# A change to a kernel

A Trainium2 kernel in raw Bass. Each change is traced through the code before it is run; then its result is given, and at the end why.

## The inputs

From the reference program:

~~~python
kernel_name = 'mk_gnn_resnorm_d4_gnn_r16_6ea98e'
~~~

The reference program's inputs, by name, type and shape:

~~~text
x: float32 [6250, 256]
src: int32 [100000]
dst: int32 [100000]
edge_weight: float32 [100000]
edge_weight1: float32 [100000, 1]
L0_gnn_W: float32 [512, 256]
L0_gnn_b: float32 [256]
L1_gnn_W1: float32 [256, 256]
L1_gnn_att_src1: float32 [4, 64]
L1_gnn_att_dst1: float32 [4, 64]
L1_gnn_b1: float32 [256]
L1_gnn_W2: float32 [256, 64]
L1_gnn_att_src2: float32 [1, 64]
L1_gnn_att_dst2: float32 [1, 64]
L1_gnn_b2: float32 [64]
L1_gnn_Wf: float32 [64, 256]
L1_gnn_bf: float32 [256]
L2_gnn_weight: float32 [256, 256]
L2_gnn_bias: float32 [256]
L3_gnn_W1: float32 [256, 256]
L3_gnn_b1: float32 [256]
L3_gnn_W2: float32 [256, 256]
L3_gnn_b2: float32 [256]
L3_gnn_W3: float32 [256, 256]
L3_gnn_b3: float32 [256]
L3_gnn_mw1: float32 [1, 8]
L3_gnn_mb1: float32 [8]
L3_gnn_mw2: float32 [8, 1]
L3_gnn_mb2: float32 [1]
~~~

## The kernel

This version passes the check below. Parts that the changes do not touch are left out, as marked.

~~~python
import itertools
import math
from collections import namedtuple
from contextlib import ExitStack, contextmanager
import numpy as np
import concourse.bass as bass
from concourse import mybir
P = 128
RING = 16
HALF = RING // 2
BUFS = 4
BATCH = 4
ONEHOTS = 8
AHEAD = 16
WITHIN = 2
COPIES = 4
GROUPS = 3
GROUP = 512
GROUP_TURNS = 12
STEPS = 4
# ... lines 21 to 26 stand in the diff
INT32 = mybir.dt.int32
ALU = mybir.AluOpType
ACT = mybir.ActivationFunctionType
AXX = mybir.AxisListType.X
ENGINES = mybir.ALL_ENGINES
def sizes(nodes, edges):
    tiles = math.ceil(edges / P / RING) * RING
    blocks = 2 * math.ceil((nodes + P) / P / 2)
    return tiles, blocks
class Graph:
    pass
def dense_sizes(g):
    g.turns = GROUPS * GROUP_TURNS + WITHIN
    g.first_dense = g.nodes - GROUPS * GROUP
    g.real_tiles = math.ceil(g.edges / P)
    g.rows = math.ceil(g.nodes / P)
    g.tail = g.tiles - g.tiles // RING * TAIL_BATCH
    g.untouched = math.ceil(g.first_dense / P) + 3
@contextmanager
def phase(nc, *names):
    sems = {n: nc.alloc_semaphore(name=f"{n}_{nc.next_id()}") for n in names}
    with nc.Block() as block:
        yield block, namedtuple("Semaphores", list(sems))(**sems)
    nc.clear_and_free_semaphores(list(sems.values()))
    nc.all_engine_barrier(sem_only=True)
@contextmanager
def entered_if(nc, flag):
    value = nc.values_load(flag[0:1, 0:1], engines=ENGINES, min_val=0, max_val=1,
# ... lines 55 to 59 left out
    def sbuf(name, shape, dtype=FP32):
        return stack.enter_context(nc.sbuf_tensor(f"{name}_{nc.next_id()}", shape, dtype))
    def psum(name, shape=(P, 512), dtype=FP32):
        return stack.enter_context(nc.psum_tensor(f"{name}_{nc.next_id()}", list(shape), dtype))
    return sbuf, psum
def aggregate(nc, g, table, features, weights, heads, first_pass, softmax=False):
    chunks = math.ceil(features / P)
    width = features // chunks
# ... lines 68 to 71 left out
    with ExitStack() as stack:
        sbuf, psum = tiles_of(stack, nc)
# ... lines 74 to 85 left out
        with phase(nc, "index_ready", "issued", "landed", "scaled", "onehot_ready", "summed", "added", "own",
# ... lines 87 to 89 left out
            def _(pool):
                with pool.Fori(0, loops) as i:
                    for k in range(RING):
                        if k % HALF == 0:
                            pool.wait_ge(s.index_ready, i * 2 + (k // HALF + 1))
                        if k % BATCH == 0:
# ... lines 96 to 99 left out
                            pool.sem_inc(s.issued, 1)
# ... lines 101 to 125 left out
            def _(pe):
                pe.sem_inc(s.summed, batches)
                with pe.Fori(0, loops) as i:
                    for k in range(RING):
# ... lines 130 to 138 left out
                        left = scaled_rows[:, k % ONEHOTS, :] if scaling else rows[:, k, :]
# ... lines 140 to 149 left out
            def _(dve):
# ... lines 151 to 177 left out
                def scale(i, batch):
# ... lines 179 to 189 left out
                    nc.vector.tensor_tensor(
                        scaled_rows[:, at:at + BATCH, :].rearrange("p i (h v) -> p i h v", h=heads),
                        rows[:, slots, 0:features].rearrange("p i (h v) -> p i h v", h=heads),
                        weight.unsqueeze(3).to_broadcast([P, BATCH, heads, share]), ALU.mult).then_inc(s.scaled, 1)
# ... lines 194 to 232 left out
class Normalised:
# ... lines 234 to 247 left out
    def dve_first(self, dve, s, j, b):
# ... lines 249 to 251 left out
        dve.sem_inc(s.issued, 1)
# ... lines 253 to 269 left out
def nodes_of(b, count=P):
# ... lines 271 to 277 left out
def copy_sums(block, act, s, j, b, runs, zeros):
# ... lines 279 to 281 left out
    here = block.g.acc[:, :, nodes_of(b)]
    block.nc.scalar.copy(block.sums[:], here).then_inc(s.sums_ready, 1)
    act.wait_ge(s.sums_ready, j + 1)
    act.sem_inc(s.landed, 1)
    block.nc.scalar.copy(here, zeros).then_inc(s.cleared, 1)
class ScaledBlock:
# ... lines 288 to 292 left out
        self.own_rows, self.left = sbuf("own_rows", [P, g.features]), sbuf("left", [P, 2, P])
# ... lines 294 to 312 left out
    def pe_first(self, pe, s, j, b, runs):
        matmul, identity = self.nc.tensor.matmul, self.g.identity[:]
# ... lines 315 to 332 left out
    def act_first(self, act, s, j, b, runs, zeros):
        act.wait_ge(s.turned, j + 2)
        act.wait_ge(s.multiplied, j + 1)
        self.nc.scalar.activation(self.left[:], by_chunk(self.turned), ACT.Relu).then_inc(s.left_ready, 1)
        self.nc.scalar.copy(self.g.acc[:, :, nodes_of(b)], zeros).then_inc(s.cleared, 1)
# ... lines 338 to 354 left out
class WeightedBlock:
# ... lines 356 to 362 left out
        self.sums, self.left = sbuf("sums", [P, 2, P]), sbuf("left", [P, 2, P])
# ... lines 364 to 384 left out
    def pe_first(self, pe, s, b, runs):
        matmul, to = self.nc.tensor.matmul, self.product[:, 0:self.g.features]
# ... lines 387 to 390 left out
        matmul(to, self.g.identity[:], x_of(self.g, b), start=False, stop=True).then_inc(s.multiplied, 1)
# ... lines 392 to 444 left out
class LastBlock:
# ... lines 446 to 456 left out
    def sync(self, sync, s, j, b, following):
# ... lines 458 to 460 left out
        count = min(P, max(0, self.g.nodes - b * P))
# ... lines 462 to 469 left out
    def pe_first(self, pe, s, j, b, runs):
        matmul, identity, to = self.nc.tensor.matmul, self.g.identity[:], self.product[:, 0:self.g.features]
# ... lines 472 to 503 left out
        sbuf, psum = tiles_of(stack, nc)
# ... lines 505 to 509 left out
        ends = kind(nc, g, sbuf, psum, **fields)
# ... lines 511 to 638 left out
    turns = {t: [t - WITHIN] for t in range(WITHIN, g.turns)}
# ... lines 640 to 645 left out
        for at, b in enumerate(these):
            turns[n * GROUP_TURNS + 1 + at * gap].append(b)
    final = list(range(free, g.untouched - 1, -1))
    for at, b in enumerate(final):
# ... lines 650 to 666 left out
        at, end, parts = n * STEPS, last_step(n) + 1, []
# ... lines 668 to 679 left out
        sbuf, psum = tiles_of(stack, nc)
# ... lines 681 to 689 left out
        ends = kind(nc, g, sbuf, psum, **fields)
# ... lines 691 to 875 left out
class AttentionBlock:
# ... lines 877 to 881 left out
        self.width = features // self.chunks
# ... lines 883 to 885 left out
        self.sums, self.left = sbuf("sums", [self.width, self.chunks, P]), sbuf("left", [self.width, self.chunks, P])
# ... lines 887 to 912 left out
    def pe_first(self, pe, s, b, runs):
        matmul, identity = self.nc.tensor.matmul, self.g.identity
# ... lines 915 to 949 left out
        to = self.own_scaled[:, self.features:self.features + 1] if self.folded else self.own_weight[:]
# ... lines 951 to 1045 left out
class SecondAttentionBlock(AttentionBlock):
# ... lines 1047 to 1066 left out
        to = self.product[:, 0:self.g.features]
# ... lines 1068 to 1078 left out
    def act_later(self, act, s, b):
        act.wait_ge(s.normal_ready, b + 1)
        act.sem_inc(s.landed, 1)
        self.nc.scalar.copy(x_of(self.g, b), self.normalised.normal[:]).then_inc(s.x_ready, 1)
# ... lines 1083 to 1086 left out
    def dve_late(self, dve, s, b):
# ... lines 1088 to 1090 left out
        dve.sem_inc(s.issued, 1)
# ... lines 1092 to 1094 left out
        dve.sem_inc(s.issued, 1)
# ... lines 1096 to 1098 left out
def attention_pass(nc, g, table, kind, inside, **fields):
    loops, batches, per_half = g.tiles // RING, RING // BATCH, HALF // BATCH
    with ExitStack() as stack:
        sbuf, psum = tiles_of(stack, nc)
        ends = kind(nc, g, sbuf, psum, own=table, **fields)
        features, heads, chunks, width = ends.features, ends.heads, ends.chunks, ends.width
# ... lines 1105 to 1125 left out
        with phase(nc, "index_ready", "issued", "landed", "onehot_ready", "summed", "added", "cleared", "scaled",
# ... lines 1127 to 1132 left out
            def _(pool):
                with pool.Fori(0, loops) as i:
                    for k in range(RING):
                        if k % HALF == 0:
                            pool.wait_ge(s.index_ready, i * 2 + (k // HALF + 1))
                        if k % BATCH == 0:
                            pool.wait_ge(s.summed, i * batches + (k // BATCH + 1))
                            pool.sem_inc(s.issued, 1)
# ... lines 1141 to 1145 left out
            def _(sync):
                def load_half(i, n):
# ... lines 1148 to 1155 left out
                    sync.dma_start(dst_row[:, h, :], g.dst_flat[0:1, bass.ds(i * (RING * P) + n * (HALF * P), HALF * P)]
                                   .to_broadcast([P, HALF * P])).then_inc(row_loaded[h], 16)
# ... lines 1158 to 1283 left out
            def _(dve):
# ... lines 1285 to 1313 left out
                def batch_of(i, batch):
# ... lines 1315 to 1322 left out
                    here = rows[:, slots, 0:features].rearrange("p i (h v) -> p i h v", h=heads)
                    nc.vector.tensor_tensor(here, here, weight_bank[:, batch, :, :].unsqueeze(3)
                                            .to_broadcast([P, BATCH, heads, share]), ALU.mult).then_inc(s.scaled, 1)
                def add(h, base, summed, before):
# ... lines 1327 to 1329 left out
                    here = g.acc[0:lanes, 0:chunks, window]
# ... lines 1331 to 1377 left out
def scatter_by_source(nc, g, support, spare, scratch, zeros, histogram, first_pass):
    with ExitStack() as stack:
        sbuf, psum = tiles_of(stack, nc)
        x_window = sbuf("x_window", [P, 2, g.features])
        source_row = sbuf("source_row", [P, 2, HALF, P], INT32)
# ... lines 1383 to 1388 left out
        index = sbuf("index", [P, 2, HALF], INT32)
# ... lines 1390 to 1412 stand in the diff
            def _(pool):
                if first_pass:
# ... lines 1415 to 1420 left out
                with pool.Fori(0, g.tiles // RING) as i:
                    for k in range(RING):
# ... lines 1423 to 1428 left out
                        pool.sem_inc(s.issued, 1)
# ... lines 1430 to 1438 left out
            def _(sync):
# ... lines 1440 to 1450 left out
                def tail(i):
                    if not first_pass:
                        return
                    piece = g.matrix.rearrange("(i p z) a -> p i (z a)", p=P, i=g.tiles // RING)[:, bass.ds(i, 1), :]
# ... lines 1455 to 1462 stand in the diff
                    for h in range(2):
# ... lines 1464 to 1468 left out
                        sync.dma_start(
                            source_row[:, h, :, :].rearrange("p k e -> p (k e)"),
                            g.source_flat[0:1, bass.ds((i * 2 + h) * (HALF * P), HALF * P)]
                            .to_broadcast([P, HALF * P])).then_inc(row_loaded[h], 16)
# ... lines 1473 to 1480 left out
                sync.dma_start(source_row[:, 0, :, :].rearrange("p k e -> p (k e)"),
                               g.source_flat[0:1, 0:HALF * P].to_broadcast([P, HALF * P])
                               ).then_inc(row_loaded[0], 16)
            @block.scalar
            def _(act):
                act.sem_inc(s.cross_copied, 2)
                act.sem_inc(s.rows_ready, 2)
                def copy_rows(i, k):
                    act.wait_ge(s.multiplied, i * RING + (RING + k + 1))
                    act.wait_ge(scattered[k % HALF], i * 32 + 16 * (k // HALF + 2))
                    nc.scalar.copy(rows[:, k % HALF, :], rows_bank[k % 2][:, 0:g.features]).then_inc(s.rows_ready, 1)
                with act.Fori(0, g.tiles // RING) as i:
                    for k in range(RING):
                        if k % HALF == 0:
                            nc.scalar.copy(values[:, k // HALF, :, :],
                                           g.edge_values[:, bass.ds(i * RING + k, HALF), :]
                                           ).then_inc(s.values_ready, 1)
                        act.wait_ge(s.crossed, i * RING + (BUFS + k + 1))
                        nc.scalar.copy(cross[:, k % BUFS, :], cross_bank[k % 2][:, 0:P]).then_inc(s.cross_copied, 1)
# ... lines 1500 to 1503 left out
            def _(pe):
                pe.sem_inc(s.crossed, BUFS)
                pe.sem_inc(s.multiplied, RING)
                def multiply(i, k):
                    if k % HALF == 0:
                        pe.wait_ge(x_loaded[k // HALF], i * 16 + 16)
                    pe.wait_ge(s.cross_copied, i * RING + (k + 3))
# ... lines 1511 to 1534 stand in the diff
                        pe.wait_ge(s.matrices, i * RING + (RING + k + 1))
# ... lines 1536 to 1538 left out
                        if k % HALF == 0:
                            pe.wait_ge(s.values_ready, i * 2 + (k // HALF + 1))
                            pe.wait_ge(s.counted, i * 2 + (k // HALF + 1))
                        nc.tensor.matmul(counts_bank[k // HALF][0:3, 0:P], values[:, k // HALF, k % HALF, :],
                                         onehots[:, b, :], start=(k % HALF == 0), stop=(k % HALF == HALF - 1)
# ... lines 1544 to 1551 stand in the diff
                if first_pass:
                    nc.vector.memset(histogram[:], 0.0).then_inc(s.counted, 2)
# ... lines 1554 to 1558 left out
                def index_half(i, h, ahead):
                    dve.wait_ge(row_loaded[h], i * 16 + 16 * (ahead + 1))
# ... lines 1561 to 1568 left out
                    here = bass.ds(i * RING + halves * HALF, HALF)
                    nc.vector.scalar_tensor_tensor(moved[:, h, :], repeats[:, h, :], 0.5, g.to_spare[:, here],
                                                   ALU.is_gt, ALU.mult).then_inc(s.own, 1)
# ... lines 1572 to 1574 left out
                    nc.vector.tensor_tensor(index[:, h, :], moved[:, h, :], g.source_float[:, here],
                                            ALU.add).then_inc(s.index_ready, 1)
# ... lines 1577 to 1623 stand in the diff
                        base = dve.value_load(g.half_base[0:1, bass.ds(i * 2 + (h + 1), 1)], min_val=0,
                                              max_val=(g.blocks - 1) * P)
                        for k in range(HALF):
                            b, tile = k % BUFS, bass.ds(i * RING + (h * HALF + k), 1)
                            if first_pass:
                                tail_step(i, h * HALF + k)
                            dve.wait_ge(s.crossed, i * RING + (h * HALF + k + 1))
                            nc.vector.tensor_scalar(onehots[:, b, :], g.iota[:], g.half_offset[:, tile], None,
                                                    ALU.is_equal)
                            nc.vector.tensor_scalar(same_source[:, b, :], source_row[:, h, k, :],
                                                    g.source_float[:, tile],
                                                    g.edge_values[:, tile, 0:1].rearrange("p a v -> p (a v)"),
                                                    ALU.is_equal, ALU.mult).then_inc(s.matrices, 1)
                        index_half(i, 1 - h, h)
                        window = bass.ds(base, P)
                        dve.wait_ge(s.crossed, i * RING + (BUFS + HALF * (h + 1)))
# ... lines 1640 to 1651 stand in the diff
            bounds_check=g.matrix.shape[0] - 1, oob_is_err=False).then_inc(g.matrix_written, 16)
def windows(nc, g, one_pass, first_always=True, before=None, after=None):
# ... lines 1654 to 1684 left out
def linker(engine, sem):
    count = [0]
    def link(instruction):
        count[0] += 1
        instruction.then_inc(sem, 1)
        engine.wait_ge(sem, count[0])
    link.count = count
# ... lines 1692 to 1700 left out
def set_up(nc, g, t, support, zeros):
    with ExitStack() as stack:
        sbuf, psum = tiles_of(stack, nc)
# ... lines 1704 to 1709 left out
        dst_float = sbuf("dst_float", [P, g.tiles])
# ... lines 1711 to 1715 left out
        gate = sbuf("gate", [P, g.tiles])
        mlp = sbuf("mlp", [P, 25])
        widest, uneven = sbuf("widest", [1, 1]), sbuf("uneven", [1, 1])
        parts = 2 * HALF // COPIES
        lead = sbuf("lead", [1, groups_after(g)])
        tail_tiles = g.tiles - g.tail
        tail_dst, later = sbuf("tail_dst", [P, tail_tiles]), sbuf("later", [P, tail_tiles])
        dense_tiles = g.real_tiles - g.turns * RING
        all_gathered = sbuf("all_gathered", [P, 1])
        full, outside = sbuf("full", [P, dense_tiles]), sbuf("outside", [P, 3])
# ... lines 1726 to 1729 left out
        with phase(nc, "loaded", "iota", "own", "relu", "added", "gated", "kept",
# ... lines 1731 to 1752 left out
            def _(act):
                act.wait_ge(s.loaded, 16 * 12)
                act.wait_ge(s.zeros_ready, 1)
                for n in range(COPIES):
                    flat = support[n].rearrange("n f -> (n f)")
# ... lines 1758 to 1781 left out
            def _(dve):
# ... lines 1783 to 1799 left out
                link(nc.vector.tensor_copy(g.source_float[:], g.source[:, 0:g.tiles + HALF]))
                nc.vector.tensor_scalar(g.to_spare[:], g.source_float[:], small[:, 3:4], -1.0,
# ... lines 1802 to 1804 left out
                link(nc.vector.tensor_tensor(
                    g.half_offset[:].rearrange("p (n k) -> p n k", k=HALF),
                    dst_float[:].rearrange("p (n k) -> p n k", k=HALF),
# ... lines 1808 to 1822 stand in the diff
                                             ALU.subtract))
                for n in range(1, GROUPS):
                    link(nc.vector.tensor_scalar(later[:], tail_dst[:], g.nodes - n * GROUP - 0.5,
                                                 float((g.rows * P + 1) * GROUP), ALU.is_lt, ALU.mult))
                    link(nc.vector.tensor_tensor(entry, entry, later[:], ALU.add))
                link(nc.vector.tensor_scalar(later[:], tail_dst[:], g.nodes - 0.5, SKIPPED, ALU.is_gt, ALU.mult))
                nc.vector.tensor_tensor(full[:, 0:dense_tiles - 1], base_all[:, first + 1:g.real_tiles],
                                        base_all[:, first:g.real_tiles - 1], ALU.is_equal)
# ... lines 1831 to 1865 left out
def degrees(nc, g, histogram, beside):
    with ExitStack() as stack:
        sbuf, psum = tiles_of(stack, nc)
        ones, one = sbuf("ones", [P, P]), sbuf("one", [P, 1])
# ... lines 1870 to 1875 left out
        after, totals = psum("after")[:, 0:g.blocks], psum("totals")[:, 0:g.blocks]
        with phase(nc, "own", "turned", "numbered", "counted", "rooted", "degree") as (block, s):
# ... lines 1878 to 1881 left out
            def _(pe):
# ... lines 1883 to 1888 left out
                nc.tensor.matmul(after, g.earlier[:], number[:], start=True, stop=True).then_inc(s.counted, 1)
# ... lines 1890 to 1921 left out
    first, op0, op1 = (g.reset, ALU.add, ALU.max) if largest else (g.keep, ALU.mult, ALU.add)
    row_first = g.reset_row if largest else g.keep_row
    with ExitStack() as stack:
        sbuf, psum = tiles_of(stack, nc)
        ends = sbuf("ends", [P, columns])
# ... lines 1927 to 1953 left out
def gather_logits(nc, g, table, heads, out):
    with ExitStack() as stack:
        sbuf, _ = tiles_of(stack, nc)
        rows = sbuf("rows", [P, RING, heads])
        index = sbuf("index", [P, RING], INT32)
        with phase(nc, "index_ready", "issued", "copied", "gathered0", "gathered1") as (block, s):
            gathered = [s.gathered0, s.gathered1]
            @block.gpsimd
            def _(pool):
                with pool.Fori(0, g.tiles // RING) as i:
                    for k in range(RING):
                        if k % HALF == 0:
                            pool.wait_ge(s.index_ready, i * 2 + (k // HALF + 1))
                            pool.sem_inc(s.issued, 1)
# ... lines 1968 to 1986 left out
def store_edges(nc, g, pairs):
    with phase(nc, "stored") as (block, s):
        @block.sync
        def _(sync):
            for dram, tile in pairs:
                sync.dma_start(dram, tile, allow_slow_non_contiguous=True).then_inc(s.stored, 16)
            sync.wait_ge(s.stored, 16 * len(pairs))
# ... lines 1994 to 2021 left out
        sbuf, psum = tiles_of(stack, nc)
# ... lines 2023 to 2058 left out
def attend(nc, g, table, logits, features, heads, segment, scratch, planes, kind, inside, clear, again, before, **fields):
# ... lines 2060 to 2089 left out
    with entered_if(nc, g.narrow_range):
        with ExitStack() as stack:
            sbuf, _ = tiles_of(stack, nc)
            own_bound = sbuf("own_bound", [P, g.blocks, heads])
            with phase(nc, "own", "exponents") as (block, s):
                @block.vector
                def _(dve):
                    link = linker(dve, s.own)
                    own, dst = g.alpha_self[:, :, 0:heads], g.self_logits[:, :, heads:2 * heads]
# ... lines 2099 to 2122 left out
def normalisers(nc, g, heads):
    banks, per_bank = 4, 4
    with ExitStack() as stack:
        _, psum = tiles_of(stack, nc)
        turned = [psum(f"turned{n}") for n in range(banks)]
        groups = [range(b, min(b + per_bank, g.blocks)) for b in range(0, g.blocks, per_bank)]
        with phase(nc, "turned", "added") as (block, s):
# ... lines 2130 to 2139 left out
            def _(dve):
                for n, group in enumerate(groups):
                    here = slice(group[0] * P, (group[-1] + 1) * P)
# ... lines 2143 to 2150 left out
        sbuf, psum = tiles_of(stack, nc)
# ... lines 2152 to 2209 left out
def lay_out_weights(nc, g, exponents, inverse, spare, heads, planes):
# ... lines 2211 to 2214 left out
    with ExitStack() as stack:
        sbuf, psum = tiles_of(stack, nc)
        by_tile = sbuf("by_tile", [rows, heads, groups, P])
# ... lines 2218 to 2253 left out
def combine(nc, g, spec):
    chunks = math.ceil(spec.features / P)
    width = spec.features // chunks
# ... lines 2257 to 2263 left out
    depth, ahead = ring_of(body)
    def nodes(i, j, count=1):
# ... lines 2266 to 2268 left out
    with ExitStack() as stack:
        sbuf, psum = tiles_of(stack, nc)
# ... lines 2271 to 2283 left out
        if turn:
            left = sbuf("left", [width, depth, chunks, P])
# ... lines 2286 to 2294 left out
        with phase(nc, "issued", "product_used", "added", "loaded0", "loaded1", "scaled", "copied", "turned", "summed", "left_ready",
# ... lines 2296 to 2452 left out
            def _(dve):
# ... lines 2454 to 2467 left out
                def add_own(i, j):
                    b = j % depth
                    if both:
                        wait_loaded(dve, i, j)
                        here = support_rows[:, j // group, j % group, :, :]
# ... lines 2473 to 2530 left out
                def statistics(i, j):
                    dve.wait_ge(s.added, i * body + (j + 1))
                    dve.sem_inc(s.issued, 1)
# ... lines 2534 to 2549 left out
def project(nc, g, spec):
# ... lines 2551 to 2555 left out
    depth, ahead = ring_of(body)
    further = min(ahead + 1, depth - 1)
    def nodes(i, j, count=1):
# ... lines 2559 to 2561 left out
    with ExitStack() as stack:
        sbuf, psum = tiles_of(stack, nc)
        if product_of:
            left = sbuf("left", [P, depth, chunks, P])
# ... lines 2566 to 2693 left out
def load(nc, *pairs):
    with phase(nc, "loaded") as (block, s):
        @block.sync
        def _(sync):
            for tile, dram in pairs:
                sync.dma_start(tile, dram, allow_slow_non_contiguous=True).then_inc(s.loaded, 16)
            sync.wait_ge(s.loaded, 16 * len(pairs))
# ... lines 2701 to 2704 left out
def load_weights(nc, pairs, factors):
    with ExitStack() as stack:
        sbuf, _ = tiles_of(stack, nc)
# ... lines 2708 to 2710 left out
        with phase(nc, "own", "loaded") as (block, s):
            @block.sync
            def _(sync):
# ... lines 2714 to 2721 left out
                sync.wait_ge(s.loaded, 16 * (3 * len(factors) + len(pairs)))
            @block.vector
            def _(dve):
                link = linker(dve, s.own)
                dve.wait_ge(s.loaded, 16 * (3 * len(factors) + len(pairs)))
# ... lines 2727 to 2739 left out
def build_program(nc, t, output):
    nodes, features, edges = t.nodes, t.x.shape[1], t.edges
    tiles, blocks = sizes(nodes, edges)
    g = Graph()
    g.nodes, g.edges, g.features, g.tiles, g.blocks = nodes, edges, features, tiles, blocks
    dense_sizes(g)
    padded, slots = blocks * P, tiles * P
    heads, hidden = t.L1_gnn_att_src1.shape
    def dram(name, shape):
        return nc.dram_tensor(name, shape, FP32, kind="Internal").ap()
# ... lines 2750 to 2755 stand in the diff
    logits1, logits2 = dram("gat_logits1", [padded, heads]), dram("gat_logits2", [padded, 1])
    norm1, norm2, norm3 = (dram(f"norm{n}", [padded, features]) for n in (1, 2, 3))
# ... lines 2758 to 2762 left out
    with ExitStack() as stack:
        sbuf, _ = tiles_of(stack, nc)
# ... lines 2765 to 2770 left out
        g.half_last_window = sbuf("half_last_window", [1, 1], INT32)
        g.half_offset = sbuf("half_offset", [P, tiles])
        edge_space = sbuf("edge_space", [P, 4 * tiles + 2 * HALF])
        g.source_float = edge_space[:, 0:tiles + HALF]
        g.to_spare = edge_space[:, tiles + HALF:2 * (tiles + HALF)]
        g.keep = edge_space[:, 2 * (tiles + HALF):3 * tiles + 2 * HALF]
# ... lines 2777 to 2787 stand in the diff
        g.identity = sbuf("identity", [P, P])
        g.x = sbuf("x", [P, blocks, features])
# ... lines 2790 to 2799 left out
        gate = g.edge_values[:, :, 1:2].rearrange("p i a -> p a i")
# ... lines 2801 to 2890 left out
        full, rest = nodes // P, nodes % P
# ... lines 2892 to 2917 left out
        for n, (w, b) in enumerate(((t.L3_gnn_W2, t.L3_gnn_b2), (t.L3_gnn_W3, t.L3_gnn_b3))):
            dense_pass(nc, g, gcn[n], gate, ScaledBlock, own=gcn[n], factor=w, bias=b, store=gcn[n + 1])
            again_if_uneven(nc, g, gcn[n], gate, lambda: None, lambda n=n, w=w, b=b: scaled_again(n, w, b))
        dense_pass(nc, g, gcn[2], gate, LastBlock, own=gcn[2], output=output)
        again_if_uneven(nc, g, gcn[2], gate, lambda: load(nc, (g.x[:], by_block(norm3))), last_again)
_PLAIN = ["L0_gnn_W", "L0_gnn_b", "L1_gnn_W1", "L1_gnn_att_src1", "L1_gnn_att_dst1", "L1_gnn_b1",
          "L1_gnn_W2", "L1_gnn_att_src2", "L1_gnn_att_dst2", "L1_gnn_b2", "L1_gnn_Wf", "L1_gnn_bf",
          "L2_gnn_weight", "L2_gnn_bias", "L3_gnn_W1", "L3_gnn_b1", "L3_gnn_W2", "L3_gnn_b2", "L3_gnn_W3",
          "L3_gnn_b3", "L3_gnn_mw1", "L3_gnn_mb1", "L3_gnn_mw2", "L3_gnn_mb2"]
# ... lines 2927 to 2937 stand in the diff
    before = np.concatenate([np.full(1, -1, dst.dtype), dst[:-1]])
    arrays = {n: np.ascontiguousarray(inputs[n]) for n in _PLAIN}
# ... lines 2940 to 2946 stand in the diff
    return arrays
def kernel(**inputs):
    import concourse.bacc as bacc
    from concourse.bass_utils import run_bass_kernel_spmd
    arrays = lay_out(inputs)
    nc = bacc.Bacc("TRN2", target_bir_lowering=False, num_devices=1)
    t = {n: nc.dram_tensor(f"in_{n}", a.shape, mybir.dt.from_np(a.dtype), kind="ExternalInput").ap()
         for n, a in arrays.items()}
    t.update(nodes=inputs["x"].shape[0], edges=inputs["src"].shape[0])
# ... lines 2956 to 2959 left out
~~~

## The check

Each version is built for the chip and then run in the instruction-level simulator with its race detector on. The run must end, and the outputs must be finite and agree with the reference within bounds. A version can fail by a data race, a semaphore race, a deadlock, NaN or inf, wrong values, a read of memory that it has not written, or a refusal by the build. The simulator fills memory that was never written with NaN and refuses most reads of bytes that still belong to an earlier tile.

## Change 1, to the kernel above

~~~diff
--- before.py
+++ after.py
@@ -21,6 +21,7 @@
 TAIL_BATCH = 4
 SKIPPED = float(2 ** 24)
 KEY = 2048.0
+TAIL_STEPS = 2 * TAIL_BATCH + 1
 BIG = 1e30
 WIDEST = 60.0
 FP32 = mybir.dt.float32
@@ -1390,23 +1391,19 @@
         cross = sbuf("cross", [P, BUFS, P])
         rows = sbuf("rows", [P, HALF, g.features])
         if first_pass:
-            width = TAIL_BATCH * P
+            width = (TAIL_BATCH + 2) * P
             tail_source, tail_dst = sbuf("tail_source", [P, width], INT32), sbuf("tail_dst", [P, width], INT32)
-            tail_row, tail_scrap = sbuf("tail_row", [P, width]), sbuf("tail_scrap", [P, TAIL_BATCH, P])
-            pairs = [(u, max(u - 1, 0), min(u + 2, TAIL_BATCH)) for u in range(-1, TAIL_BATCH + 1)]
-            ends = list(itertools.accumulate((to - at) * P for _, at, to in pairs))
-            places = {u: end - (to - at) * P for (u, at, to), end in zip(pairs, ends)}
-            equal = sbuf("equal", [P, ends[-1]])
-            again, ones = sbuf("again", [P, TAIL_BATCH]), sbuf("ones", [P, 1])
-            total_bank = psum("total_bank")
+            tail_row = sbuf("tail_row", [P, width])
+            tail_scrap = sbuf("tail_scrap", [P, 2, 3 * P])
+            totals, again = sbuf("totals", [P, TAIL_BATCH]), sbuf("again", [P, TAIL_BATCH])
+            gate_rows = psum("gate_rows", (P, 1024))
         cross_bank = [psum(f"cross_bank{n}") for n in range(2)]
         rows_bank = [psum(f"rows_bank{n}") for n in range(2)]
         counts_bank = [psum(f"counts_bank{n}") for n in range(2)]
         names = [f"scattered{k}" for k in range(HALF)]
         with phase(nc, "kept", "x_loaded0", "x_loaded1", "row_loaded0", "row_loaded1", "own", "index_ready",
                    "issued", "matrices", "crossed", "cross_copied", "multiplied", "rows_ready", "counted",
-                   "values_ready", "tail_loaded", "tail_keyed", "tail_own", "tail_again", "equal_ready", "tail_summed",
-                   "tail_copied", *names) as (block, s):
+                   "values_ready", "tail_loaded", "tail_keyed", "tail_own", "gates_ready", "gates_used", *names) as (block, s):
             scattered = s[-HALF:]
             x_loaded, row_loaded = [s.x_loaded0, s.x_loaded1], [s.row_loaded0, s.row_loaded1]
             @block.gpsimd
@@ -1455,8 +1452,8 @@
                     sync.dma_start(piece.rearrange("p i z -> p (i z)"), zeros[:, 0:piece.shape[2]]
                                    ).then_inc(g.matrix_zeroed, 16)
                     sync.wait_ge(s.tail_keyed, i + 1)
-                    for tile, flat in ((tail_source, g.source_flat), (tail_dst, g.dst_flat)):
-                        sync.dma_start(tile[:], flat[0:1, bass.ds(i * width + g.tail * P, width)]
+                    for tile, flat in ((tail_source, g.tail_source_flat), (tail_dst, g.tail_dst_flat)):
+                        sync.dma_start(tile[:], flat[0:1, bass.ds(i * (TAIL_BATCH * P), width)]
                                        .to_broadcast([P, width])).then_inc(s.tail_loaded, 16)
                 def loads(i):
                     tail(i)
@@ -1511,24 +1508,16 @@
                     pe.wait_ge(s.rows_ready, i * RING + (k + 1))
                     nc.tensor.matmul(rows_bank[k % 2][:, 0:g.features], cross[:, k % BUFS, :],
                                      x_window[:, k // HALF, :], start=True, stop=True).then_inc(s.multiplied, 1)
-                parts = [(u, v, False) for u, at, to in pairs for v in range(at, to)] if first_pass else []
-                parts += [(v - 1, v, True) for v in range(TAIL_BATCH)] if first_pass else []
-                first_at, per_tile = HALF + 1, 4
-                def tail_products(i, k):
-                    n = (k - first_at) * per_tile
-                    if k < first_at or n >= len(parts):
-                        return
+                def gate_row(i, n):
                     if n == 0:
-                        pe.wait_ge(s.equal_ready, i + 1)
-                        pe.wait_ge(s.tail_copied, i + 1)
-                    for at, (u, v, count) in list(enumerate(parts))[n:n + per_tile]:
-                        left = equal[:, places[u] + (v - max(u - 1, 0)) * P:][:, 0:P]
-                        right = ones[:] if count else g.tail_gate[:, bass.ds(i * TAIL_BATCH + (u + 1), 1)]
-                        to = TAIL_BATCH + v if count else v
-                        done = nc.tensor.matmul(total_bank[:, to:to + 1], left, right, start=at == 0,
-                                                stop=at == len(parts) - 1)
-                    if n + per_tile >= len(parts):
-                        done.then_inc(s.tail_summed, 1)
+                        pe.wait_ge(s.gates_used, i)
+                    gate = g.tail_gate[:, bass.ds(i * TAIL_BATCH + n, 1)].to_broadcast([P, P])
+                    done = nc.tensor.matmul(gate_rows[:, n * P:(n + 1) * P], gate, g.identity[:], start=True, stop=True)
+                    if n == TAIL_BATCH + 1:
+                        done.then_inc(s.gates_ready, 1)
+                if first_pass:
+                    for n in range(TAIL_BATCH + 2):
+                        gate_row(0, n)
                 with pe.Fori(0, g.tiles // RING) as i:
                     for k in range(RING):
                         b = k % BUFS
@@ -1544,8 +1533,8 @@
                                          ).then_inc(s.crossed, 1)
                         if k > 0:
                             multiply(i, k - 1)
-                        if first_pass:
-                            tail_products(i, k)
+                        if first_pass and HALF <= k < HALF + TAIL_BATCH + 2:
+                            gate_row(i + 1, k - HALF)
                     multiply(i, RING - 1)
             @block.vector
             def _(dve):
@@ -1577,47 +1566,43 @@
                 def tail_step(i, k):
                     here = bass.ds(i * TAIL_BATCH, TAIL_BATCH)
                     if k == 0:
-                        dve.wait_ge(s.tail_summed, i + 1)
-                        nc.vector.tensor_copy(g.matrix_value[:, here], total_bank[:, 0:TAIL_BATCH])
-                        dve.wait_ge(s.tail_again, i + 1)
-                        nc.vector.tensor_tensor(again[:], again[:], total_bank[:, TAIL_BATCH:2 * TAIL_BATCH], ALU.add
-                                                ).then_inc(s.tail_own, 1)
-                    if k == 1:
-                        dve.wait_ge(s.tail_own, i * 2 + 1)
-                        nc.vector.tensor_scalar(again[:], again[:], 0.5, SKIPPED, ALU.is_gt, ALU.mult
-                                                ).then_inc(s.tail_own, 1)
-                        if isinstance(i, int):
-                            return
                         dve.wait_ge(s.tail_loaded, i * 32 + 32)
                         nc.vector.scalar_tensor_tensor(tail_row[:], tail_source[:], KEY, tail_dst[:], ALU.mult, ALU.add
                                                        ).then_inc(s.tail_keyed, 1)
-                    if k == 2:
-                        dve.wait_ge(s.tail_own, i * 2 + 2)
-                        nc.vector.tensor_tensor(g.matrix_index[:, here], again[:], g.tail_entry[:, here], ALU.add
-                                                ).then_inc(s.tail_copied, 1)
-                        if isinstance(i, int):
-                            return
-                        dve.wait_ge(s.tail_keyed, i + 2)
-                    if 2 <= k < 2 + len(pairs):
-                        u, at, to = pairs[k - 2]
-                        key = g.tail_key[:, bass.ds(i * TAIL_BATCH + (u + 1), 1)]
-                        done = nc.vector.tensor_scalar(equal[:, places[u]:places[u] + (to - at) * P],
-                                                       tail_row[:, at * P:to * P], key, None, ALU.is_equal)
-                        if k == 1 + len(pairs):
-                            done.then_inc(s.equal_ready, 1)
-                    v = k - (HALF + 2)
+                    v = k - 2
                     if 0 <= v < TAIL_BATCH:
-                        key = g.tail_key[:, bass.ds(i * TAIL_BATCH + (v + 1), 1)]
-                        done = nc.vector.scalar_tensor_tensor(tail_scrap[:, v, :], tail_row[:, v * P:(v + 1) * P], key,
-                                                              g.earlier[:], ALU.is_equal, ALU.mult,
-                                                              accum_out=again[:, v:v + 1])
+                        if v == 0:
+                            dve.wait_ge(s.tail_keyed, i + 2)
+                            dve.wait_ge(s.gates_ready, i + 1)
+                        key = g.tail_key[:, bass.ds(i * TAIL_BATCH + v, 1)]
+                        done = nc.vector.scalar_tensor_tensor(
+                            tail_scrap[:, v % 2, :], tail_row[:, v * P:(v + 3) * P], key,
+                            gate_rows[:, v * P:(v + 3) * P], ALU.is_equal, ALU.mult, accum_out=totals[:, v:v + 1])
+                        done.then_inc(s.tail_own, 1)
                         if v == TAIL_BATCH - 1:
-                            done.then_inc(s.tail_again, 1)
+                            dve.wait_ge(s.tail_own, i * TAIL_STEPS + TAIL_BATCH)
+                            dve.sem_inc(s.gates_used, 1)
+                    if k == HALF - 2:
+                        nc.vector.tensor_copy(g.matrix_value[:, here], totals[:])
+                    v = k - HALF
+                    if 0 <= v < TAIL_BATCH:
+                        if v < 2:
+                            dve.wait_ge(s.tail_own, i * TAIL_STEPS + TAIL_BATCH)
+                        else:
+                            dve.wait_ge(s.tail_own, i * TAIL_STEPS + TAIL_BATCH + v - 1)
+                        key = g.tail_key[:, bass.ds(i * TAIL_BATCH + v, 1)]
+                        nc.vector.scalar_tensor_tensor(
+                            tail_scrap[:, v % 2, 0:2 * P], tail_row[:, v * P:(v + 2) * P], key, g.ahead[:], ALU.is_equal,
+                            ALU.mult, accum_out=again[:, v:v + 1]).then_inc(s.tail_own, 1)
+                    if k == HALF + TAIL_BATCH:
+                        dve.wait_ge(s.tail_own, i * TAIL_STEPS + 2 * TAIL_BATCH)
+                        nc.vector.tensor_scalar(again[:], again[:], 0.5, SKIPPED, ALU.is_gt, ALU.mult
+                                                ).then_inc(s.tail_own, 1)
+                    if k == HALF + TAIL_BATCH + 1:
+                        dve.wait_ge(s.tail_own, i * TAIL_STEPS + 2 * TAIL_BATCH + 1)
+                        nc.vector.tensor_tensor(g.matrix_index[:, here], again[:], g.tail_entry[:, here], ALU.add)
                 if first_pass:
                     dve.sem_inc(s.tail_keyed, 1)
-                    nc.vector.memset(ones[:], 1.0)
-                    nc.vector.memset(again[:], 0.0).then_inc(s.tail_again, 1)
-                    nc.vector.memset(total_bank[:, 0:2 * TAIL_BATCH], 0.0).then_inc(s.tail_summed, 1)
                 index_half(0, 0, 0)
                 with dve.Fori(0, g.tiles // RING) as i:
                     for h in range(2):
@@ -1640,12 +1625,9 @@
                         dve.wait_ge(s.counted, i * 2 + (h + 2))
                         nc.vector.tensor_tensor(histogram[:, window], histogram[:, window],
                                                 counts_bank[h][0:3, 0:P], ALU.add).then_inc(s.counted, 1)
-                if first_pass:
-                    for k in range(3):
-                        tail_step(g.tiles // RING, k)
 def write_matrix(nc, g, pool, first, count):
     for n in range(first, first + count):
-        at = g.turns * RING - g.tail + TAIL_BATCH + n
+        at = g.turns * RING - g.tail + n
         nc.gpsimd.indirect_dma_start(
             g.matrix, bass.IndirectOffsetOnAxis(ap=g.matrix_index[:, at:at + 1], axis=0),
             g.matrix_value[:, at:at + 1], None,
@@ -1808,15 +1790,14 @@
                     base_all[:].rearrange("p (n k) -> p n k", k=HALF)[:, :, 0:1].to_broadcast([P, groups, HALF]),
                     ALU.subtract))
                 nc.vector.tensor_copy(g.edge_values[:, :, 0], weight[:])
-                first, dense = g.turns * RING, slice(g.turns * RING, g.tiles)
-                entry = g.tail_entry[:, TAIL_BATCH:]
-                nc.vector.memset(g.tail_entry[:, 0:TAIL_BATCH], 0.0)
-                nc.vector.memset(g.tail_key[:], -1.0)
+                first = g.turns * RING
+                entry = g.tail_entry[:]
                 nc.vector.memset(g.tail_gate[:, tail_tiles + 1:], 0.0)
                 link(nc.vector.tensor_copy(tail_dst[:], dst_float[:, g.tail:]))
-                nc.vector.scalar_tensor_tensor(
-                    g.tail_key[:, first - g.tail + 1:tail_tiles + 1], g.source_float[:, dense], KEY,
-                    dst_float[:, dense], ALU.mult, ALU.add)
+                nc.vector.memset(g.ahead[:, 0:P], 1.0)
+                nc.vector.tensor_copy(g.ahead[:, P:], g.earlier[:])
+                nc.vector.scalar_tensor_tensor(g.tail_key[:], g.source_float[:, g.tail:g.tiles], KEY, tail_dst[:],
+                                               ALU.mult, ALU.add)
                 link(nc.vector.scalar_tensor_tensor(entry, g.source_float[:, g.tail:g.tiles], float(GROUP),
                                                     tail_dst[:], ALU.mult, ALU.add))
                 link(nc.vector.tensor_scalar(entry, entry, float(g.nodes - GROUP), None,
@@ -2750,6 +2731,7 @@
     g.half_offset_dram = dram("half_offset_dram", [P, tiles])
     g.half_base_float_dram = dram("half_base_float_dram", [1, tiles // HALF])
     g.source_flat, g.dst_flat, g.x_dram = t.src_flat, t.dst_flat, t.x
+    g.tail_source_flat, g.tail_dst_flat = t.src_tail, t.dst_tail
     support = [dram(f"support{n}", [padded + P, features]) for n in range(COPIES)]
     spare = dram("spare", [HALF, 2, P, P])
     rows1, rows2 = dram("gat_rows1", [padded, features + 2 * heads]), dram("gat_rows2", [padded, hidden + 2])
@@ -2777,11 +2759,12 @@
         g.reset = edge_space[:, 3 * tiles + 2 * HALF:]
         g.rows_space = edge_space[:, 0:3 * STEPS * features]
         g.earlier = sbuf("earlier", [P, P])
-        g.tail_key = sbuf("tail_key", [P, tiles - g.tail + 2])
-        g.tail_gate = sbuf("tail_gate", [P, tiles - g.tail + 2])
-        g.tail_entry = sbuf("tail_entry", [P, tiles - g.tail + TAIL_BATCH])
-        g.matrix_index = sbuf("matrix_index", [P, tiles - g.tail + TAIL_BATCH], INT32)
-        g.matrix_value = sbuf("matrix_value", [P, tiles - g.tail + TAIL_BATCH])
+        g.tail_key = sbuf("tail_key", [P, tiles - g.tail])
+        g.ahead = sbuf("ahead", [P, 2 * P])
+        g.tail_gate = sbuf("tail_gate", [P, tiles - g.tail + 2 + TAIL_BATCH])
+        g.tail_entry = sbuf("tail_entry", [P, tiles - g.tail])
+        g.matrix_index = sbuf("matrix_index", [P, tiles - g.tail], INT32)
+        g.matrix_value = sbuf("matrix_value", [P, tiles - g.tail])
         g.keep_row = sbuf("keep_row", [8, P])
         g.reset_row = sbuf("reset_row", [8, P])
         g.iota = sbuf("iota", [P, P])
@@ -2927,11 +2910,19 @@
 def lay_out(inputs):
     nodes, edges = inputs["x"].shape[0], inputs["src"].shape[0]
     tiles, blocks = sizes(nodes, edges)
+    g = Graph()
+    g.nodes, g.edges, g.tiles, g.blocks = nodes, edges, tiles, blocks
+    dense_sizes(g)
     def pad(a, value, front=0):
         a = np.asarray(a).reshape(-1)
         whole = np.full(tiles * P + front, value, a.dtype)
         whole[front:front + edges] = a
         return whole[:tiles * P]
+    def tail(a, value):
+        around = np.full((tiles - g.tail + 2) * P, value, a.dtype)
+        first = g.turns * RING
+        around[(first - g.tail + 1) * P:(tiles - g.tail + 1) * P] = a[first * P:]
+        return around.reshape(1, -1)
     def by_tile(a):
         return np.ascontiguousarray(a.reshape(tiles, P).T)
     src, dst = pad(inputs["src"], 0), pad(inputs["dst"], nodes)
@@ -2940,7 +2931,8 @@
     x = np.zeros((blocks * P, inputs["x"].shape[1]), np.float32)
     x[:nodes] = inputs["x"]
     dst_flat = np.concatenate([dst, np.full(2 * HALF * P, nodes, dst.dtype)])
-    arrays.update(x=x, src_flat=src.reshape(1, -1), dst_flat=dst_flat.reshape(1, -1), src_tile=by_tile(src), src_chunk=src.reshape(P, tiles), dst_tile=by_tile(dst),
+    arrays.update(x=x, src_flat=src.reshape(1, -1), dst_flat=dst_flat.reshape(1, -1), src_tail=tail(src, 0),
+                  dst_tail=tail(dst, nodes + 1), src_tile=by_tile(src), src_chunk=src.reshape(P, tiles), dst_tile=by_tile(dst),
                   dst_chunk=dst.reshape(P, tiles), before_chunk=before.reshape(P, tiles),
                   weight_tile=by_tile(pad(inputs["edge_weight"], 0)),
                   attr_tile=by_tile(pad(inputs["edge_weight1"], 0)))
~~~

### Trace

1. Hunks in order.
   - `TAIL_STEPS = 9`.
   - Buffers in `scatter_by_source`: width 4*128 becomes 6*128. `equal` and `ones` are dropped. `tail_scrap` is [P,2,384]. `totals` and `again` are [P,4]. PSUM `gate_rows` is (P,1024) fp32, 4 KiB, two banks.
   - Semaphores: `gates_ready` and `gates_used` replace five names.
   - Sync: loads come from `tail_source_flat`/`tail_dst_flat` at `i*512`, length 768.
   - PE: `gate_row(i, n)`, six before the loop and six per trip at k=8..13.
   - DVE: `tail_step` is rewritten and the epilogue dropped.
   - `write_matrix`: index shift of 4 removed.
   - `set_up`: tail_key, ahead and tail_entry are rebuilt.
   - `build_program`: tile sizes. `lay_out`: host arrays `src_tail`, `dst_tail`.

2. PSUM space. The scatter stack has cross_bank 2, rows_bank 2, counts_bank 2, and gate_rows at 4 KiB, which makes 8 banks of 2 KiB. That fits exactly, provided no outer PSUM tensor is alive; `build_program` shows `sbuf, _`. Each matmul writes `gate_rows[:, n*128:(n+1)*128]`: n=0..3 is bank 0, n=4,5 is bank 1. None crosses a bank boundary.

3. gate_row operands. Left is `g.tail_gate[:, ds(i*4+n,1)].to_broadcast([P,P])`, K=128, M=128, free step 0. Right is identity. out[m, j] = sum_k gate[k]*I[k,j] = gate[j], a row of gates on every partition. `start=True` clears has_written for the bank, but each matmul is a complete group that overwrites, so cleared neighbours keep their data. Is a stationary operand with step 0 legal? FWL allows column steps from -1,023 to 1,024, and fp32 gets no FWL, so step 0 is inside any stated range.

4. tail_gate indices. With T = tiles/16, tiles - tail = 4T. The width is 4T+2+4 = 4T+6. The last trip i=T-1 calls gate_row(T, n) with n up to 5: column 4T+5, the last one. In bounds. `memset(g.tail_gate[:, tail_tiles+1:], 0.0)` covers 4T+1..4T+5. Columns 0..4T are written by the gate code left out, whose target is unchanged by the diff: before, `u+1` for u=-1 read column 0, and column v+1 belonged to tile v. Those reads covered 0..4T+1, so the old writers had to cover 0..4T.

5. Gate semantics. For tile v of group i, the window is `tail_row[:, v*P:(v+3)*P]`. The row data begin one tile earlier: `around` has 4T+2 tiles and position 0 is the pad before tile 0. So window tiles v..v+2 are tail tiles v-1, v, v+1, and gate columns v..v+2 are those same tiles. The key is `tail_key[:, i*4+v]`, now without the +1 shift, and its array has 4T columns. These match.

6. Host array. `around[(first-g.tail+1)*P:(4T+1)*P] = a[first*P:]`. The right side has (tiles-first)*P elements and the left has (tiles-g.tail+1-first+g.tail-1)*P, the same, provided first >= g.tail. Is it? tail = tiles - 4T = 12T and first = 38*16 = 608, so this requires 12T <= 608 or T <= 50. The previous code sliced `tail_key[:, first-g.tail+1:...]` and wrote at `turns*RING - tail + 4 + n`, so it relied on the same condition. The arguments `src` and `dst` are 1-D of tiles*P from `pad`. The helper `tail` is called with the padded `src` and `dst`; `a.dtype` exists. The last load in trip T-1 is (T-1)*512+768 = (4T+2)*128, exactly the array length. In bounds.

7. Keys of tiles before `first`. Formerly -1, now real keys for tiles tail..first-1. The rows hold 0*2048 + nodes+1 there. A real edge of those tiles has key src*2048+dst with dst<nodes, so equality with 0*2048+nodes+1 needs dst=nodes+1-src*2048, and the sorted dst of those tiles does not take that value. No match occurs, so totals are 0. Their matrix entries are written only from n starting at `turns*RING - tail`, so they are unused.
   Could the padded row value nodes+1 affect the dense tiles? Pad edges in dense tiles have dst=nodes, key = nodes, not nodes+1. A match is impossible. Padding edges with dst=nodes still match each other as before, and `later` with SKIPPED handles `tail_dst > nodes-0.5`.

8. Exactness. KEY*src + dst with nodes=6250 is below 2^24, exact in fp32.

9. "again" semantics. `tail_row[:, v*P:(v+2)*P]` is tiles v-1 and v, and `g.ahead` is 1.0 for the first 128 and `earlier` for the second. Before, again was PE's equal[u=v-1] summed against ones, plus the DVE accum of tile v with `earlier`. Check the matmul: left = equal for u=v-1 in rows of tile v, out[m] = sum over partitions (edges of tile v-1) of equality with edge m of v. Same count: matches in the previous tile plus earlier ones in the same tile. Was `earlier` used with partition as own edge and column as other edge? Yes, identical to the old operand orientation. Agreed.

10. DVE timeline, trip i. k=0: wait tail_loaded i*32+32, write tail_row, tail_keyed -> i+2 (preset 1). Sync waits `tail_keyed >= i+1` before loading trip i: trip 0 passes on the preset, trip 1 needs 2, after the key op of trip 0. The overwrite of tail_source is ordered.
   But the key op of trip i+1 overwrites tail_row after trip i's readers on the same queue. The last readers increment tail_own to 9i+8; DVE waits for that at k=12. Closed.

11. tail_own counts per trip. v=0..3 accumulators: 4. again v=0..3: 4. tensor_scalar at k=12: 1. The total is 9 = TAIL_STEPS. The waits are i*9+4 at v=3, i*9+4 at k=8,9, i*9+4+v-1 (v=2: 5, v=3: 6), i*9+8 at k=12, and i*9+9 at k=13. For v=2 at k=10, tail_scrap slot 0 was last written by again v=0, whose increment makes 5. Good. For v=3, slot 1 came from again v=1, count 6. Good.

12. First four steps' scrap. v=2 writes `tail_scrap[:, 0, :]` after v=0 with no wait for v=0. Is that a write-after-write race? Both are VectorE, at k=2 and k=4. Between them DVE runs waits `s.crossed` and other vector ops. VectorE is strict FIFO, and the DRAIN holds the next op until the pipe empties. The old code rewrites `onehots[:, b, :]` each BUFS with a wait on crossed, which rests on PE having read it. For scrap v=2 against v=0, no increment from v=0 is waited on directly. Intervening waits: `crossed >= i*16 + h*8+k+1` at k=4 needs i*16+5. `crossed` is preset BUFS=4, so 5 means the crossing of tile 0 has finished, which consumed `matrices` of tile 0, issued before v=0 (v=0's step runs at k=2 before its matrices). At k=4 the tail_step precedes that step's wait; the last wait was at k=3, crossed >= 4, the preset in trip 0.

13. Does that leave v=0 and v=2 unordered? The `again` waits show care for tail_scrap slot reuse (v>=2 waits for v-2's count), which suggests the detector may want it there. For v=2, four vector ops lie between: k=2's two tensor_scalar, v=1, and k=3's two. The Trainium skill says the stale read vanishes with one intervening DVE op and that the next op does not start until the pipe empties. Write-after-write in a FIFO pipeline lands in order. The old code also had same-queue write-after-write: `again[:, v]` accum of trip i+1 after the scalar op, ordered there by tail_own. That gives no precedent for v=0/v=2.

14. Search for a covering wait in steady state. At k=2 of trip i, `crossed >= 16i+3` at most; at k=3, `crossed >= 16i+4`, meaning PE finished tile 16i-1. Nothing waits on PE work later than v=0. `tail_own` is first waited at v=3, for count 4. So no semaphore orders v=0 before v=2, nor v=1 before v=3. Are same-engine writes accepted? Printed evidence: `onehots[:, b, :]` is written by an instruction with no increment, then `same_source` with `matrices`; PE reads `onehots` on the strength of the second one's increment. So completion in queue order is relied on there: waiting on a later instruction's increment covers an earlier one. Hence the order of writes is the pipeline's; strict FIFO with the DRAIN keeps v=2's writes after v=0's.

15. totals read. At k=6, `tensor_copy(g.matrix_value, totals)` follows the wait for 9i+4 at v=3. Closed. Next trip's v=0 rewrites totals after the copy; waits for 9i+8 and later instructions lie between, and the copy precedes them. Closed.

16. gates. `gates_used` is incremented by `dve.sem_inc` after `wait_ge(tail_own, 9i+4)`, so the four reads are done. PE for trip i+1 waits `gates_used >= i+1` at n=0 (k=8). DVE reaches that at k=5 of half 0, independent of PE's k=8. No deadlock, for PE at k=8 has already crossed tiles 0..7. The preloop gate_row(0,0) waits >= 0. `gates_ready` is i+1 after six rows; DVE waits i+1. At the end, PE leaves gates_ready at T+1 with DVE having waited for T; the phase's `clear_and_free_semaphores` clears it.

17. Bank collisions. DVE reads gate_rows only during k=2..5; PE writes after gates_used and before gates_ready. Reads for v=2,3 span both banks, 256..639 and 384..767. Is an operand crossing banks legal? TRN2 allows reading multiple PSUM banks in one instruction. One PSUM input plus SBUF tail_row and a [P,1] key is legal on VectorE.

18. sync and tail_loaded. The tail load of trip i occurs in `loads(i)`, and the wait is now at k=0 rather than k=1. Trip i's load requires `tail_keyed >= i+1`, set by trip i-1's k=0. Does `loads(i)` depend on DVE progress beyond k=0 of trip i? The lines within are left out, but `tail(i)` comes first in it. Formerly trip i's key op ran at k=1 after the same count; little changes.

19. Key wait: `tail_keyed >= i+2` at v=0, met by its own k=0. matrix_index is INT32 with values up to 2^24 scale, as before. `tail_entry` is now 4T wide; `entry` covers all of it. `later` and `full` use `first`, still defined; `dense` is dropped, and the lines left out between 1831 and 1865 may use it, unseen.

20. set_up order. `link(tensor_copy(tail_dst, ...))` waits, then tail_key reads `tail_dst[:]`. Good. `g.ahead[:, P:]` is copied from `g.earlier`. Who writes `g.earlier`? Lines 1726 to 1799 are left out; the phase lists "iota", "kept", and degrees uses it later. If it were built on VectorE under link it is ready; the deciding line is unseen. memset and copy of `ahead` are read in a later phase, after the barrier.

21. SBUF growth in scatter: tail_source and tail_dst +1 KiB each, row +1 KiB, scrap 2048 to 3072, equal removed. Pairs: u=-1 1, 0 2, 1 3, 2 3, 3 2, 4 1 = 12 tiles = 6 KiB dropped. Net is about -2 KiB. `ahead` adds 1 KiB permanently. `g.matrix_*` shrink slightly.

22. matrix_value consumers. write_matrix uses `at = turns*RING - tail + n`, matching the unshifted columns. The old epilogue handled the last group one trip late; now trip T-1 writes its own columns 4T-4..4T-1. Consistent.

23. Weighing. No certain fault appears. The riskiest new access is the reuse of `tail_scrap` slots by v=2 and v=3 without a semaphore, closed by queue order on one engine and the four instructions between. The second is `g.ahead` copied from `g.earlier`, whose writer is not printed. The gate rows are closed by `dve.wait_ge(s.tail_own, i * TAIL_STEPS + TAIL_BATCH)` before `sem_inc(s.gates_used, 1)`. The forecast is a pass, with a race as the main alternative.

Verdict before the run: it passes the check (chance of passing: 72 in 100).

### Result

The version was refused by the build.

~~~text
AssertionError: a register-held lhsT / LDWEIGHTS address is not supported with float32 operands
  line 2815, in <lambda>: windows(nc, g, lambda first: scatter_by_source(nc, g, support, spare, scratch, zeros[:], histogram,
  line 1500, in scatter_by_source: @block.tensor
  line 1537, in _: gate_row(i + 1, k - HALF)
  line 1515, in gate_row: done = nc.tensor.matmul(gate_rows[:, n * P:(n + 1) * P], gate, g.identity[:], start=True, stop=True)
~~~

## Trying a fix

The message refuses a float32 matmul whose `lhsT` address is held in a register. It arises at line 1537, `gate_row(i + 1, k - HALF)`, where `i` is the loop variable of `pe.Fori`. There `bass.ds(i * TAIL_BATCH + n, 1)` gives `gate` a register-held column, and the new matmul passes `gate` as its stationary operand. The six calls `gate_row(0, n)` stand earlier, have constant columns and drew no refusal, so the broadcast itself was accepted. The former `tail_products` used its register-held `g.tail_gate` column as the moving operand. Step 3 weighed only the step of 0. A repair can supply the six gate columns at a fixed address, refilled once per trip after PE has read them. VectorE already waits for `gates_ready` and signals `gates_used`, so its copy can carry that signal. No other printed matmul has a register-held `lhsT`.

~~~diff
--- before.py
+++ after.py
@@ -1398,4 +1398,5 @@
             totals, again = sbuf("totals", [P, TAIL_BATCH]), sbuf("again", [P, TAIL_BATCH])
             gate_rows = psum("gate_rows", (P, 1024))
+            gate_now = sbuf("gate_now", [P, TAIL_BATCH + 2])
         cross_bank = [psum(f"cross_bank{n}") for n in range(2)]
         rows_bank = [psum(f"rows_bank{n}") for n in range(2)]
@@ -1511,6 +1512,6 @@
                 def gate_row(i, n):
                     if n == 0:
-                        pe.wait_ge(s.gates_used, i)
-                    gate = g.tail_gate[:, bass.ds(i * TAIL_BATCH + n, 1)].to_broadcast([P, P])
+                        pe.wait_ge(s.gates_used, i + 1)
+                    gate = gate_now[:, n:n + 1].to_broadcast([P, P])
                     done = nc.tensor.matmul(gate_rows[:, n * P:(n + 1) * P], gate, g.identity[:], start=True, stop=True)
                     if n == TAIL_BATCH + 1:
@@ -1582,5 +1583,7 @@
                         if v == TAIL_BATCH - 1:
                             dve.wait_ge(s.tail_own, i * TAIL_STEPS + TAIL_BATCH)
-                            dve.sem_inc(s.gates_used, 1)
+                            nc.vector.tensor_copy(
+                                gate_now[:], g.tail_gate[:, bass.ds(i * TAIL_BATCH + TAIL_BATCH, TAIL_BATCH + 2)]
+                                ).then_inc(s.gates_used, 1)
                     if k == HALF - 2:
                         nc.vector.tensor_copy(g.matrix_value[:, here], totals[:])
@@ -1604,4 +1607,5 @@
                 if first_pass:
                     dve.sem_inc(s.tail_keyed, 1)
+                    nc.vector.tensor_copy(gate_now[:], g.tail_gate[:, 0:TAIL_BATCH + 2]).then_inc(s.gates_used, 1)
                 index_half(0, 0, 0)
                 with dve.Fori(0, g.tiles // RING) as i:
~~~

Every `lhsT` address is now constant. The first copy makes `gates_used` 1, and trip i makes it i+2, the count that `gate_row(i + 1, 0)` awaits. Each refill follows the wait for `gates_ready` at i+1, so PE has finished reading. The last slice ends at column 4T+6, the width of `g.tail_gate`, and `gate_now` adds 24 bytes per partition. The unwaited reuse of `tail_scrap` by v=2 and v=3 is the main race that the refusal may have hidden. A pass is likelier. Chance of passing: 66 in 100.

The patched version failed with a data race.

~~~text
RaceCondition: Single-core race (core 0)
WRITE(tail_scrap_398) without proper synchronization with prior op WRITE(tail_scrap_398) which is DVE instruction #96, but this WRITE is only synchronized with DVE instructions through #91.
Prior Instruction I-1674 : DVE TensorScalarPtr out=[dt.float32@tail_scrap_398_set:[[768, 128], [1, 384]], dt.float32@totals_399_set:[[4, 128], [1, 1]]] in=[dt.float32@tail_row_397_set:[[768, 128], [1, 384]], dt.float32@tail_key_59_set:R[DVE_tmp_1679][[196, 128], [1, 1]], dt.float32@gate_rows_401_set:[[1024, 128], [1, 384]]] op0=AluOpType.is_equal reverse0=False op1=AluOpType.mult reverse1=False apply_transpose=False is_tensor_scalar_addr=False is_scalar_tensor_tensor=True is_tensor_tensor_scan=False negate_second_output=False  update:S[tail_own_426]++1
[cut]
~~~

### A second try, on top of the first

The float32 refusal is gone and the run reaches the scatter; a fault that the refusal hid now shows. A VectorE write of `tail_scrap` meets an earlier VectorE write, instruction #96, while its waits cover only instructions through #91. The prior write is 384 wide, reads `gate_rows` and increments `tail_own`, so it is one of the first four accumulating steps; the later instruction's own line is cut. Slot `v % 2` makes v=2 rewrite what v=0 wrote and v=3 what v=1 wrote, yet no wait on `tail_own` stands before either. Steps 12 to 14 saw the gap but let queue order close it. A repair can wait for the slot's earlier write: `i * TAIL_STEPS + 1` at v=2 and `i * TAIL_STEPS + 2` at v=3. The second group waits already, at v=0 and v=1 for all four, then for count v-1 beyond them.

~~~diff
--- before.py
+++ after.py
@@ -1576,4 +1576,6 @@
                             dve.wait_ge(s.tail_keyed, i + 2)
                             dve.wait_ge(s.gates_ready, i + 1)
+                        if v >= 2:
+                            dve.wait_ge(s.tail_own, i * TAIL_STEPS + v - 1)
                         key = g.tail_key[:, bass.ds(i * TAIL_BATCH + v, 1)]
                         done = nc.vector.scalar_tensor_tensor(
~~~

At v=2 the new wait covers the write of v=0, and at v=3 that of v=1. Both counts come from instructions issued earlier on the same engine, so no deadlock arises and the nine increments per trip stay. Slot reuse across trips follows the wait for count 8, and `totals`, `again` and `gate_now` are likewise rewritten after waits. What remains is wrong values or a race at lines left out. A pass is likely. Chance of passing: 80 in 100.

The patched version passed the check.

The run confirms that the build accepts `gate_now` as `lhsT` and that the wait ends the `tail_scrap` race; the patched version was not run on a chip. The patch removes both reported faults and keeps the change. No printed line reads `tail_scrap`, so the order of its writes reaches no result shown: the added wait satisfies the race detector rather than mending a value. `gates_used` now rises only after the VectorE copy, and v=2 and v=3 await earlier steps. A separate `tail_scrap` slot per `v` would have avoided that wait. No run tested the prologue copy alone.

## Why change 1 failed

The deciding rule comes from the build's message: a float32 stationary operand needs an address fixed at build time. The step of 0 is not the reason, because the patched version keeps it. Before the change only the moving operand was register-held, while `left` came from `equal` at Python offsets.

The race report gives the second rule: a VectorE write over an earlier VectorE write needs a wait or an explicit drain that covers the earlier one. Before the change each of the four steps had its own `tail_scrap[:, v, :]`.

On a chip. The build refuses this version, so no program exists and nothing reaches a chip.

The trace in hindsight. Step 3 went wrong. It asked "Is a stationary operand with step 0 legal?" and closed on the FWL step range, after saying that fp32 gets no FWL. It never asked whether the start address was static. The clue was that the change moved the register-held slice from `right` to the weight side.

Three smaller steps were also partly false. Step 1 said that `gates_ready` and `gates_used` replace five names; the diff removes four: `tail_again`, `equal_ready`, `tail_summed` and `tail_copied`. Step 7 said that no key of a tile before `first` matches. That holds against the padded rows, but the window of tile `first - 1` also covers the real rows of tile `first`, so an equal edge there can match. Its conclusion stands, because those columns are not written out. Step 19 said that `later` uses `first`; of the two, only `full` does so in the printed lines.

Steps 12 to 14 leaned on queue order and the DRAIN for `tail_scrap` reuse, and the run after the first try reported a race there. The Trainium skill's VectorE page warns that the DRAIN is no data-visibility fence, and its finding about one intervening op concerns reads after writes. Step 13 also miscounted, and step 23 repeated its four: five vector ops lie between `v=0` and `v=2`, two plus one plus two. Step 14's precedent, `onehots` covered by the increment of `same_source`, still rests on a wait, and `v=2` had none. Step 23 did name this reuse as the riskiest access.

To carry over. When a change makes a slice at a `Fori`-dependent offset the lhsT of a float32 matmul, check that its address is static, even if the same slice was accepted as the moving operand.
